# A change to a kernel

A Trainium2 kernel in raw Bass. Each change is traced through the code before it is run; then its result is given, and at the end why.

## The inputs

From the reference program:

~~~python
kernel_name = 'mk_prb_d1_jaxref_r8_3b02d2'
~~~

The reference program's inputs, by name, type and shape:

~~~text
L0_attn_hidden_states: float32 [2, 512, 512]
L0_attn_in_proj_w: float32 [18560, 512]
L0_attn_conv_w: float32 [10240, 1, 4]
L0_attn_conv_b: float32 [10240]
L0_attn_dt_bias: float32 [128]
L0_attn_A_log: float32 [128]
L0_attn_D: float32 [128]
L0_attn_norm_weight: float32 [8192]
L0_attn_out_proj_w: float32 [512, 8192]
L0_ffn_W: float32 [512, 512]
L0_ffn_b: float32 [512]
L0_ffn_A: float32 [8, 512, 16]
L0_ffn_B: float32 [8, 16, 512]
L0_ffn_p_scores: float32 [8]
~~~

## The kernel

This version passes the check below. Parts that the changes do not touch are left out, as marked.

~~~python
from contextlib import ExitStack
import concourse.bass as bass
from concourse import mybir
F32 = mybir.dt.float32
F32R = mybir.dt.float32r
BF16 = mybir.dt.bfloat16
ALU = mybir.AluOpType
ACT = mybir.ActivationFunctionType
AX_X = mybir.AxisListType.X
P = 128
BATCH = 2
SEQ = 512
T = BATCH * SEQ
HID = 512
KT = HID // P
HEADS = 128
HD = 64
NS = 128
G = 8
INTER = HEADS * HD
TAPS = 4
CH = 128
NC = SEQ // CH
TC = T // CH
TILES = INTER // P
RG = 8
KG = TILES // RG
EXPERTS, RANK = 8, 16
LN_EPS = 1e-5
RMS_EPS = 1e-5
FFN_EPS = 1e-6
CLAMP = 0.5
MASKED = -1e38
BODY = 4
ROUNDS = TILES // BODY
PAR_B, PAR_C = TILES, TILES + G
W_BIAS, W_D = TAPS, TAPS + 1
CREDIT = 2
# ... lines 39 to 42 left out
def layer_kernel(nc, x, w_pairs, w_dt, params, dt_bias, a_log, norm_w, w_out,
                 f_w, f_b, f_a, f_bm, f_p, out):
    pieces_dram = nc.dram_tensor("cs_pieces", [HEADS, 3, T], BF16, kind="Internal").ap()
    gated_dram = nc.dram_tensor("gated", [TILES, P, T], F32, kind="Internal").ap()
    ffn_dram = nc.dram_tensor("x_plus_ffn", [T, HID], F32, kind="Internal").ap()
    with ExitStack() as top:
        sems = ExitStack()
        top.enter_context(sems)
        def sem(name):
            return sems.enter_context(nc.semaphore(name))
        def alloc(stack):
            def sb(name, shape, dt=F32):
                return stack.enter_context(nc.sbuf_tensor(name, shape, dt))
            def pb(name, shape, dt=F32):
                return stack.enter_context(nc.psum_tensor(name, shape, dt))
            return sb, pb
        ffn_stored = sem("ffn_stored")
        gated_stored = [sem(f"gated_stored{b}") for b in range(BATCH)]
        with ExitStack() as front:
            sb, _ = alloc(front)
            ident = sb("ident", [P, P])
            x_hi = sb("x_hi", [P, KT, T], F32R)
            x_lo = sb("x_lo", [P, KT, T], F32R)
            par = sb("par", [P, TILES + 2 * G, 8])
            dt = sb("dt", [P, TC, HEADS])
# ... lines 68 to 90 left out
            with ExitStack() as one:
# ... lines 92 to 94 left out
                stats = sb("stats", [P, TC, 6])
                mv = sb("mv", [P, TC, 2])
                ln = sb("ln", [P, 4, TC])
                tri = sb("tri", [P, P])
                after = sb("after", [P, P])
                ones = sb("ones", [P, P])
                wd = sb("wd", [P, KT, HEADS])
# ... lines 102 to 343 left out
                    last.then_inc(whole_full, 1)
                bb.close()
            sb, pb = alloc(front)
            cb = sb("cb", [P, TC, G, CH])
            b_tok = sb("b_tok", [P, BATCH, NC - 1, G, NS])
            c_ch = sb("c_ch", [P, G, BATCH, NC - 1, CH])
            proj_bank = pb("proj_bank", [P, 2, SEQ])
            def tap_first(act, dst, b, now, done):
                act.activation(dst, proj_bank[:, b], ACT.Identity, scale=now[:, TAPS - 1:TAPS],
                               bias=now[:, W_BIAS:W_BIAS + 1]).then_inc(done, 1)
            def taps_rest(dve, dst, b, now, taps, before):
                for back in range(1, TAPS):
                    if back > 1:
                        dve.wait_ge(taps, before + back - 1)
                    dve.scalar_tensor_tensor(dst[:, back:], proj_bank[:, b, 0:SEQ - back],
                                             now[:, TAPS - 1 - back:TAPS - back], dst[:, back:],
                                             ALU.mult, ALU.add).then_inc(taps, 1)
            with ExitStack() as two:
# ... lines 362 to 370 left out
                def rounds(eng, one_group):
                    with eng.Fori(0, G // 2 - 1) as r:
                        for k in range(2):
                            one_group(r * 2 + k, k)
                    for k in range(2):
                        one_group(G - 2 + k, k)
                @block.sync
                def _(sp):
                    rounds(sp, lambda g, k: load_pair(sp, g + 2))
# ... lines 380 to 441 left out
                def _(dve):
# ... lines 443 to 448 left out
                    def keep(g, k):
                        for b in range(BATCH):
                            dve.wait_ge(turned, g * 2 + b + 1)
                            dve.tensor_scalar(b_tok[:, b, :, bass.ds(g, 1), :].rearrange("p c g n -> p c (g n)"),
                                              turn_bank[:, b, 0:(NC - 1) * CH].rearrange("p (c n) -> p c n", n=NS),
                                              1.0, None, ALU.mult).then_inc(turned_read, 1)
                        dve.wait_ge(cb_full, g + 1)
                        dve.tensor_scalar(cb[:, :, bass.ds(g, 1), :].rearrange("p c g n -> p c (g n)"),
                                          cb_bank[:].rearrange("p b (c n) -> p (b c) n", n=CH),
                                          1.0, None, ALU.mult).then_inc(cb_read, 1)
                    def both(g, k):
                        one(g + 1, 1 - k)
                        keep(g, k)
# ... lines 462 to 468 left out
                def _(pool):
                    def take(g, k):
                        for z in range(2):
                            pool.tensor_copy(par_now[:, k, z], par[:, bass.ds((PAR_B if z else PAR_C) + g, 1)].rearrange("p a w -> p (a w)")).then_inc(par_ready, 1)
                    take(0, 0)
                    take(1, 1)
                    def one(g, k):
                        split_lo(pool, g + 2, k)
                        if not isinstance(g, int) or g + 2 < G:
                            pool.wait_ge(taps, (g * 4 + 4) * (TAPS - 1))
                            take(g + 2, k)
                        pool.wait_ge(act_done, g * 4 + 2)
                        pool.tensor_copy(c_ch[:, bass.ds(g, 1)].rearrange("p g b c l -> p (g b) (c l)"),
                                         bc[:, k, 0].rearrange("p (b t) -> p b t", b=BATCH)[:, :, CH:]).then_inc(c_kept, 1)
                    rounds(pool, one)
                bb.close()
            with ExitStack() as three:
                sb, pb = alloc(three)
                hs = sb("hs", [P, 2, BATCH, SEQ])
                gate = sb("gate", [P, 2, BATCH, SEQ])
                xd = sb("xd", [P, BATCH, NC, P])
                xw = sb("xw", [P, BATCH, NC - 1, P])
                em = sb("em", [P, BATCH, NC, 2, CH])
                y = sb("y", [P, BATCH, NC, P])
                yg = sb("yg", [P, BATCH, SEQ])
                prev = sb("prev", [P, BATCH, NC - 1, P])
                seg_s = sb("seg_s", [P, 2, T], BF16)
                seg_l = sb("seg_l", [P, 2, 2, T], BF16)
                upper = sb("upper", [P, NC * CH], BF16)
                ident16 = sb("ident16", [P, P], BF16)
                par_now = sb("par_now3", [P, BODY, 8])
                seg_bank = pb("seg_bank", [P, NC, 2, CH])
                turn_bank = pb("turn_bank3", [P, NC, CH])
                diag_bank = pb("diag_bank", [P, NC, P])
                off_bank = pb("off_bank", [P, NC, P])
                state_bank = pb("state_bank", [P, NC, P])
                names = ("tap0", "taps", "hs_ready", "gate_ready", "filled", "hs_turned", "xd_ready", "xw_ready",
                         "seg_full", "exp_done", "m_ready", "states_full", "prev0", "prev_steps", "diag_full",
                         "off_full", "off_scaled", "y_ready", "y_turned", "skip_added", "gated")
                s = {n: sem("b3_" + n) for n in names}
                seg_loaded = [sem(f"seg_loaded{i}") for i in range(2)]
                consts, gate_filled, par_ready = sem("consts3"), sem("b3_gate_filled"), sem("par_ready3")
                STEPS = {"taps": TAPS - 1, "prev_steps": 4}
                def at(name, u):
                    return (u + (1 + CREDIT)) * STEPS.get(name, 1)
                def lend(eng, *owned):
                    for n in owned:
                        eng.sem_inc(s[n], CREDIT * STEPS.get(n, 1))
                def rounds(eng, tile):
                    with eng.Fori(0, ROUNDS - 1) as r:
                        for q in range(BODY):
                            tile(r * BODY + q, q, True, True)
                    for q in range(BODY):
                        t = TILES - BODY + q
                        tile(t, q, t + 1 < TILES, t + 2 < TILES)
# ... lines 524 to 526 left out
                block = bb.enter_context(nc.Block())
                @block.sync
                def _(sp):
                    sp.wait_ge(consts, 6)
                    for b in range(BATCH):
                        sp.sem_inc(gated_stored[b], 16)
                    def segments(t, slot):
                        rows = pieces_dram[bass.ds(t * 2, 2)]
                        sp.dma_start(seg_s[0:6, slot], rows.rearrange("h j n -> (h j) n")).then_inc(seg_loaded[slot], 16)
                        sp.dma_start(seg_l[6:9, slot], rows.rearrange("h j n -> j h n")).then_inc(seg_loaded[slot], 16)
                    segments(0, 0)
                    def tile(t, q, more, more2):
                        if more2:
                            load_pair(sp, t + (G + 2))
                        if more:
                            sp.wait_ge(s["seg_full"], at("seg_full", t * 2 - 1))
                            segments(t + 1, (q + 1) % 2)
                        for b in range(BATCH):
                            sp.wait_ge(s["gated"], at("gated", t * 2 + b))
                            sp.dma_start(gated_dram[bass.ds(t, 1), :, bass.ts(b, SEQ)].rearrange("a p n -> (a p) n"),
                                         yg[:, b]).then_inc(gated_stored[b], 16)
                    rounds(sp, tile)
                    for b in range(BATCH):
                        sp.wait_ge(gated_stored[b], 16 * (TILES + 1))
                @block.tensor
                def _(pe):
                    lend(pe, "filled", "hs_turned", "seg_full", "states_full", "diag_full", "off_full", "y_turned")
                    def fill(t, slot, z, b, part=None):
                        if part != 1:
                            if z == 0 and b == 0:
                                pe.wait_ge(ring["lo"], t + (G + 1))
                            if z == 0:
                                pe.wait_ge(s["gate_ready"], at("gate_ready", t * 2 + (b - 2)))
                            else:
                                pe.wait_ge(s["taps"], at("taps", t * 2 + b))
                        toks = slice(b * SEQ, (b + 1) * SEQ)
                        ks = range(KT) if part is None else range(part * KT // 2, (part + 1) * KT // 2)
                        for k in ks:
                            last = mm3(pe, proj_bank[:, b], w_hi[:, slot, z, k], w_lo[:, slot, z, k],
                                       x_hi[:, k, toks], x_lo[:, k, toks], k == 0, k == KT - 1)
                        if part != 0:
                            last.then_inc(s["filled"] if z == 0 else gate_filled, 1)
                    def turn_hs(t, q, b):
                        u = t * 2 + b
                        pe.wait_ge(s["hs_ready"], at("hs_ready", u))
                        pe.wait_ge(s["skip_added"], at("skip_added", u - 1))
                        for c in range(NC):
                            last = pe.transpose(turn_bank[:, c], hs[:, q % 2, b, bass.ts(c, CH)], ident[:])
                        last.then_inc(s["hs_turned"], 1)
                    def segs(t, q, b):
                        u = t * 2 + b
                        if b == 0:
                            pe.wait_ge(seg_loaded[q % 2], (t + (2 - q % 2)) * 16)
                        pe.wait_ge(s["exp_done"], at("exp_done", u - 1))
                        for c in range(NC):
                            if c % 2 == 0:
                                pe.matmul(seg_bank[:, c:c + 2], ident16[:], upper[:], start=True, stop=False)
                            last = pe.matmul(seg_bank[:, c], seg_s[:, q % 2, bass.ts(NC * b + c, CH)],
                                             seg_l[:, q % 2, :, bass.ts(NC * b + c, CH)], start=False, stop=c % 2 == 1)
                        last.then_inc(s["seg_full"], 1)
                    def states(t, q, b):
                        u = t * 2 + b
                        pe.wait_ge(s["xw_ready"], at("xw_ready", u))
                        pe.wait_ge(s["prev_steps"], at("prev_steps", u - 1))
                        for h in range(2):
                            for c in range(NC - 1):
                                last = pe.matmul(state_bank[:, c, bass.ts(h, HD)], b_tok[:, b, c, 2 * q + h],
                                                 xw[:, b, c, bass.ts(h, HD)], start=True, stop=True)
                        last.then_inc(s["states_full"], 1)
                    def diag(t, q, b):
                        u = t * 2 + b
                        pe.wait_ge(s["m_ready"], at("m_ready", u))
                        pe.wait_ge(s["xd_ready"], at("xd_ready", u))
                        pe.wait_ge(s["y_ready"], at("y_ready", u - 1))
                        for c in range(NC):
                            for h in range(2):
                                last = pe.matmul(diag_bank[:, c, bass.ts(h, HD)], em[:, b, c, h],
                                                 xd[:, b, c, bass.ts(h, HD)], start=True, stop=True)
                        last.then_inc(s["diag_full"], 1)
                    def off(t, q, b):
                        u = t * 2 + b
                        pe.wait_ge(s["prev_steps"], at("prev_steps", u))
                        pe.wait_ge(s["off_scaled"], at("off_scaled", u - 1))
                        for h in range(2):
                            for c in range(NC - 1):
                                last = pe.matmul(off_bank[:, c, bass.ts(h, HD)], c_ch[:, 2 * q + h, b, c],
                                                 prev[:, b, c, bass.ts(h, HD)], start=True, stop=True)
                        last.then_inc(s["off_full"], 1)
                    def turn_y(t, q, b):
                        u = t * 2 + b
                        pe.wait_ge(s["y_ready"], at("y_ready", u))
                        pe.wait_ge(s["xd_ready"], at("xd_ready", t * 2 + 1))
                        for c in range(NC):
                            last = pe.transpose(turn_bank[:, c], y[:, b, c], ident[:])
                        last.then_inc(s["y_turned"], 1)
                    pe.wait_ge(consts, 6)
                    for z in range(2):
                        for b in range(BATCH):
                            fill(0, 0, z, b)
                    def tile(t, q, more, more2):
                        slot = (q + 1) % 2
                        turn_hs(t, q, 0)
                        segs(t, q, 0)
                        if more:
                            fill(t + 1, slot, 0, 0)
                        turn_hs_second(t, q)
                        segs(t, q, 1)
                        states(t, q, 0)
                        diag(t, q, 0)
                        if more:
                            fill(t + 1, slot, 0, 1)
                        off(t, q, 0)
                        if more:
                            fill(t + 1, slot, 1, 0)
                        turn_y(t, q, 0)
                        states(t, q, 1)
                        diag(t, q, 1)
                        if more:
                            fill(t + 1, slot, 1, 1, 0)
                        off(t, q, 1)
                        if more:
                            fill(t + 1, slot, 1, 1, 1)
                        pe.wait_ge(s["skip_added"], at("skip_added", t * 2))
                        turn_y(t, q, 1)
                    def turn_hs_second(t, q):
                        u = t * 2 + 1
                        pe.wait_ge(s["hs_ready"], at("hs_ready", u))
                        pe.wait_ge(s["xd_ready"], at("xd_ready", u - 1))
                        for c in range(NC):
                            last = pe.transpose(turn_bank[:, c], hs[:, q % 2, 1, bass.ts(c, CH)], ident[:])
                        last.then_inc(s["hs_turned"], 1)
                    rounds(pe, tile)
                @block.scalar
                def _(act):
                    lend(act, "tap0", "hs_ready", "gate_ready", "exp_done", "prev0")
                    def silu_hs(t, par_t, b):
                        u = t * 2 + b
                        act.wait_ge(s["taps"], at("taps", u))
                        act.activation(hs[:, par_t, b], hs[:, par_t, b], ACT.Silu).then_inc(s["hs_ready"], 1)
                    def exps(t, b):
                        u = t * 2 + b
                        act.wait_ge(s["seg_full"], at("seg_full", u))
                        act.wait_ge(s["diag_full"], at("diag_full", u - 2))
                        act.activation(em[:, b], seg_bank[:], ACT.Exp).then_inc(s["exp_done"], 1)
                    def first_state(t, b):
                        u = t * 2 + b
                        act.wait_ge(s["states_full"], at("states_full", u))
                        act.wait_ge(s["off_full"], at("off_full", u - 2))
                        act.activation(prev[:, b, 0], state_bank[:, 0], ACT.Copy).then_inc(s["prev0"], 1)
                    for b in range(BATCH):
                        act.wait_ge(s["filled"], at("filled", b))
                        act.wait_ge(par_ready, 1)
                        tap_first(act, hs[:, 0, b], b, par_now[:, 0], s["tap0"])
                    for b in range(BATCH):
                        silu_hs(0, 0, b)
                    for b in range(BATCH):
                        act.wait_ge(gate_filled, b + 1)
                        act.activation(gate[:, 0, b], proj_bank[:, b], ACT.Silu).then_inc(s["gate_ready"], 1)
                    def tile(t, q, more, more2):
                        nxt = (q + 1) % 2
                        exps(t, 0)
                        if more2:
                            act.wait_ge(gate_filled, t * 2 + 2)
                            split_hi(act, t + (G + 2), q % 2)
                        if more:
                            tap_next(t, q, 0)
                        exps(t, 1)
                        first_state(t, 0)
                        if more:
                            tap_next(t, q, 1)
                            silu_hs(t + 1, nxt, 0)
                            silu_hs(t + 1, nxt, 1)
                            silu_gate_next(t, nxt, 0)
                        first_state(t, 1)
                        if more:
                            silu_gate_next(t, nxt, 1)
                    def tap_next(t, q, b):
                        u = t * 2 + 2 + b
                        act.wait_ge(s["filled"], at("filled", u))
                        act.wait_ge(s["skip_added"], at("skip_added", t * 2 - 2 + b))
                        act.wait_ge(par_ready, t + 2)
                        tap_first(act, hs[:, (q + 1) % 2, b], b, par_now[:, (q + 1) % BODY], s["tap0"])
                    def silu_gate_next(t, nxt, b):
                        act.wait_ge(gate_filled, t * 2 + (3 + b))
                        act.wait_ge(s["gated"], at("gated", t * 2 - 2 + b))
                        act.activation(gate[:, nxt, b], proj_bank[:, b], ACT.Silu).then_inc(s["gate_ready"], 1)
                    rounds(act, tile)
                @block.vector
                def _(dve):
                    lend(dve, "taps", "xd_ready", "m_ready", "prev_steps", "off_scaled", "y_ready", "skip_added")
                    def conv(t, q, b):
                        u = t * 2 + b
                        dve.wait_ge(s["tap0"], at("tap0", u))
                        taps_rest(dve, hs[:, q % 2, b], b, par_now[:, q % BODY], s["taps"], at("taps", u - 1))
                    def scale_hs(t, b):
                        u = t * 2 + b
                        dve.wait_ge(s["hs_turned"], at("hs_turned", u))
                        dve.wait_ge(s["diag_full"], at("diag_full", u - 2))
                        dve.wait_ge(s["xw_ready"], at("xw_ready", u - 2))
                        dve.tensor_tensor(by_head(xd[:, b]), by_head(turn_bank[:]),
                                          head(dt[:, NC * b:NC * (b + 1)], t).to_broadcast([P, NC, 2, HD]),
                                          ALU.mult).then_inc(s["xd_ready"], 1)
                    def mix(t, q, b):
                        u = t * 2 + b
                        dve.wait_ge(s["exp_done"], at("exp_done", u))
                        dve.tensor_tensor(em[:, b], em[:, b], cb[:, NC * b:NC * (b + 1), 2 * q:2 * q + 2],
                                          ALU.mult).then_inc(s["m_ready"], 1)
                    def carry(t, b):
                        u = t * 2 + b
                        dve.wait_ge(s["prev0"], at("prev0", u))
                        for c in range(1, NC - 1):
                            if c > 1:
                                dve.wait_ge(s["prev_steps"], at("prev_steps", u - 1) + 2 * (c - 1))
                            for h in range(2):
                                d = bass.ts(h, HD)
                                e = whole[:, b, c - 1, bass.ds(t * 2 + h, 1)]
                                dve.scalar_tensor_tensor(prev[:, b, c, d], prev[:, b, c - 1, d], e,
                                                         state_bank[:, c, d], ALU.mult, ALU.add).then_inc(s["prev_steps"], 1)
                    def join(t, b):
                        u = t * 2 + b
                        dve.wait_ge(s["off_full"], at("off_full", u))
                        dve.wait_ge(s["y_turned"], at("y_turned", u - 2))
                        dve.tensor_tensor(by_head(y[:, b, 1:]), by_head(off_bank[:, 0:NC - 1]),
                                          head(from_start[:, b], t).to_broadcast([P, NC - 1, 2, HD]),
                                          ALU.mult).then_inc(s["off_scaled"], 1)
                        dve.tensor_copy(y[:, b, 0], diag_bank[:, 0])
                        dve.wait_ge(s["off_scaled"], at("off_scaled", u))
                        dve.tensor_tensor(y[:, b, 1:], y[:, b, 1:], diag_bank[:, 1:], ALU.add).then_inc(s["y_ready"], 1)
                    def skip(t, q, b):
                        u = t * 2 + b
                        dve.wait_ge(s["y_turned"], at("y_turned", u))
                        dve.wait_ge(gated_stored[b], (t + 1) * 16)
                        dve.scalar_tensor_tensor(yg[:, b], hs[:, q % 2, b],
                                                 par_now[:, q, W_D:W_D + 1],
                                                 turn_bank[:].rearrange("p c l -> p (c l)"),
                                                 ALU.mult, ALU.add).then_inc(s["skip_added"], 1)
                    for b in range(BATCH):
                        conv(0, 0, b)
                    def tile(t, q, more, more2):
                        scale_hs(t, 0)
                        mix(t, q, 0)
                        if more:
                            conv(t + 1, q + 1, 0)
                        scale_hs(t, 1)
                        mix(t, q, 1)
                        carry(t, 0)
                        if more:
                            conv(t + 1, q + 1, 1)
                        join(t, 0)
                        skip(t, q, 0)
                        carry(t, 1)
                        join(t, 1)
                        skip(t, q, 1)
                    rounds(dve, tile)
                @block.gpsimd
                def _(pool):
                    pool.memset(seg_s[:], 0.0).then_inc(consts, 1)
                    pool.memset(seg_l[:], 0.0).then_inc(consts, 1)
                    pool.memset(upper[:], 0.0).then_inc(consts, 1)
                    pool.wait_ge(consts, 3)
                    pool.affine_select(out=upper[:].rearrange("p (c l) -> p c l", l=CH), in_=upper[:].rearrange("p (c l) -> p c l", l=CH),
                                       compare_op=ALU.is_ge, fill=MASKED, base=0, pattern=[[0, NC], [1, CH]], channel_multiplier=-1)
                    pool.tensor_copy(ident16[:], ident[:])
                    pool.memset(seg_s[0:9], 1.0)
                    pool.memset(seg_l[0:6, :, 1], -1.0)
                    pool.memset(seg_l[0:3, :, 0], -1.0).then_inc(consts, 1)
                    pool.wait_ge(consts, 4)
                    pool.memset(seg_l[0:3, :, 1], 0.0).then_inc(consts, 1)
                    pool.drain().then_inc(consts, 1)
                    lend(pool, "xw_ready", "gated")
                    def decay(t, b):
                        u = t * 2 + b
                        pool.wait_ge(s["xd_ready"], at("xd_ready", u))
                        pool.wait_ge(s["states_full"], at("states_full", u - 2))
                        pool.tensor_tensor(by_head(xw[:, b]), by_head(xd[:, b, 0:NC - 1]),
                                           head(to_end[:, b], t).to_broadcast([P, NC - 1, 2, HD]),
                                           ALU.mult).then_inc(s["xw_ready"], 1)
                    def gating(t, q, b):
                        u = t * 2 + b
                        pool.wait_ge(s["skip_added"], at("skip_added", u))
                        pool.wait_ge(s["gate_ready"], at("gate_ready", u))
                        pool.tensor_tensor(yg[:, b], yg[:, b], gate[:, q % 2, b], ALU.mult).then_inc(s["gated"], 1)
                    def take(t, q):
                        pool.tensor_copy(par_now[:, q % BODY], par[:, bass.ds(t, 1)].rearrange("p a w -> p (a w)")).then_inc(par_ready, 1)
                    take(0, 0)
                    take(1, 1)
                    def tile(t, q, more, more2):
                        if more2:
                            take(t + 2, q + 2)
                        decay(t, 0)
                        decay(t, 1)
                        if more2:
                            split_lo(pool, t + (G + 2), q % 2)
                        gating(t, q, 0)
                        gating(t, q, 1)
                    rounds(pool, tile)
                bb.close()
        with ExitStack() as four:
            sb, pb = alloc(four)
            OB, GB = 4, 4
# ... lines 827 to 844 left out
            LEND = 16
# ... lines 846 to 857 left out
            def _(sp):
                sp.dma_start(nw[:], norm_w).then_inc(acc_loaded, 16)
                sp.dma_start(acc[:], ffn_dram.rearrange("(c p) d -> p c d", p=P)).then_inc(acc_loaded, 16)
                def group(j, k):
                    sp.wait_ge(s4["o_lo"], at4(j * KG - 1))
                    sp.dma_start(o_raw[:], w_out[bass.ds(j, 1)].rearrange("a p k n -> (a p) k n")).then_inc(o_loaded, 16)
                    for b in range(BATCH):
                        sp.wait_ge(s4["lo"], at4(j * TC + (NC * b - NC - 1)))
                        sp.wait_ge(s4["sq"], at4(j * TC + (NC * b - NC - 1)))
                        sp.dma_start(g_raw[:, b], gated_dram[bass.ds(j * KG, KG), :, bass.ts(b, SEQ)].rearrange("k p n -> p k n")).then_inc(g_loaded[b], 16)
                groups(sp, group)
                for c in range(TC):
                    sp.wait_ge(s4["added"], at4((RG - 1) * TC + c))
                    sp.dma_start(out.rearrange("(c p) d -> p c d", p=P)[:, c], acc[:, c]).then_inc(out_stored, 16)
                sp.wait_ge(out_stored, 16 * TC)
# ... lines 873 to 944 left out
            def _(pe):
                lend4(pe, "sum_full", "out_full")
                pe.wait_ge(ready4, 1)
                def group(j, k):
                    pe.wait_ge(s4["o_lo"], at4(j * KG + (KG - 1)))
                    for c in range(TC):
                        n = j * TC + c
                        pe.wait_ge(s4["lo"], at4(n))
                        pe.wait_ge(s4["added"], at4(n - OB))
                        for i in range(KG):
                            last = mm3(pe, out_bank[:, c % OB], g_hi[:, c % GB, i], g_lo[:, c % GB, i],
                                       o_hi[:, k, i], o_lo[:, k, i], i == 0, i == KG - 1)
                        last.then_inc(s4["out_full"], 1)
                        pe.wait_ge(s4["red"], at4(n))
                        pe.wait_ge(s4["ms"], at4(n - 2))
                        pe.matmul(sum_bank[:, c % 2, 0:2], g_red[:, c % 2], one_col[:], start=True, stop=True).then_inc(s4["sum_full"], 1)
                groups(pe, group)
            bb.close()
def kernel(L0_attn_hidden_states, L0_attn_in_proj_w, L0_attn_conv_w, L0_attn_conv_b, L0_attn_dt_bias, L0_attn_A_log,
# ... lines 964 to 967 left out
    c = np.ascontiguousarray
    x = np.asarray(L0_attn_hidden_states).reshape(T, HID)
    w = np.asarray(L0_attn_in_proj_w)
    tiles = w[:INTER * 2 + 2 * G * NS].reshape(-1, P, KT, P).transpose(0, 3, 2, 1)
    gate_t, hs_t = tiles[:TILES], tiles[TILES:2 * TILES]
    b_t, c_t = tiles[2 * TILES:2 * TILES + G], tiles[2 * TILES + G:]
    pairs = np.concatenate([np.stack([c_t, b_t], axis=2), np.stack([hs_t, gate_t], axis=2)])
    w_dt = w[INTER * 2 + 2 * G * NS:].reshape(HEADS, KT, P).transpose(2, 1, 0)
    params = np.zeros((P, TILES + 2 * G, 8), w.dtype)
    params[:, :, :TAPS] = np.asarray(L0_attn_conv_w).reshape(-1, P, TAPS).transpose(1, 0, 2)
    params[:, :, W_BIAS] = np.asarray(L0_attn_conv_b).reshape(-1, P).T
    params[:, :TILES, W_D] = np.repeat(np.asarray(L0_attn_D), HD).reshape(TILES, P).T
    w_out = np.asarray(L0_attn_out_proj_w).reshape(HID, RG, KG, P).transpose(1, 3, 2, 0)
    arrays = {
        "x": x,
        "w_pairs": pairs,
        "w_dt": w_dt,
        "params": params,
        "dt_bias": np.asarray(L0_attn_dt_bias),
        "a_log": np.asarray(L0_attn_A_log),
        "norm_w": np.asarray(L0_attn_norm_weight).reshape(TILES, P).T,
        "w_out": w_out,
        "f_w": np.asarray(L0_ffn_W).reshape(HID, KT, P).transpose(2, 1, 0),
        "f_b": np.asarray(L0_ffn_b),
# ... lines 992 to 997 left out
    args = [nc.dram_tensor(k, v.shape, mybir.dt.from_np(v.dtype), kind="ExternalInput").ap() for k, v in arrays.items()]
    out = nc.dram_tensor("out", (T, HID), F32, kind="ExternalOutput").ap()
# ... lines 1000 to 1003 left out
~~~

## The check

Each version is built for the chip and then run in the instruction-level simulator with its race detector on. The run must end, and the outputs must be finite and agree with the reference within bounds. A version can fail by a data race, a semaphore race, a deadlock, NaN or inf, wrong values, a read of memory that it has not written, or a refusal by the build. The simulator fills memory that was never written with NaN and refuses most reads of bytes that still belong to an earlier tile.

## Change 1, to the kernel above

~~~diff
--- before.py
+++ after.py
@@ -30,8 +30,7 @@
 RMS_EPS = 1e-5
 FFN_EPS = 1e-6
 CLAMP = 0.5
-MASKED = -1e38
-BODY = 4
+BODY = G
 ROUNDS = TILES // BODY
 PAR_B, PAR_C = TILES, TILES + G
 W_BIAS, W_D = TAPS, TAPS + 1
@@ -61,6 +60,7 @@
         with ExitStack() as front:
             sb, _ = alloc(front)
             ident = sb("ident", [P, P])
+            tri = sb("tri", [P, P])
             x_hi = sb("x_hi", [P, KT, T], F32R)
             x_lo = sb("x_lo", [P, KT, T], F32R)
             par = sb("par", [P, TILES + 2 * G, 8])
@@ -95,7 +95,6 @@
                 stats = sb("stats", [P, TC, 6])
                 mv = sb("mv", [P, TC, 2])
                 ln = sb("ln", [P, 4, TC])
-                tri = sb("tri", [P, P])
                 after = sb("after", [P, P])
                 ones = sb("ones", [P, P])
                 wd = sb("wd", [P, KT, HEADS])
@@ -344,7 +343,7 @@
                     last.then_inc(whole_full, 1)
                 bb.close()
             sb, pb = alloc(front)
-            cb = sb("cb", [P, TC, G, CH])
+            cb = sb("cb", [P, BATCH, G, NC, CH])
             b_tok = sb("b_tok", [P, BATCH, NC - 1, G, NS])
             c_ch = sb("c_ch", [P, G, BATCH, NC - 1, CH])
             proj_bank = pb("proj_bank", [P, 2, SEQ])
@@ -453,9 +452,10 @@
                                               turn_bank[:, b, 0:(NC - 1) * CH].rearrange("p (c n) -> p c n", n=NS),
                                               1.0, None, ALU.mult).then_inc(turned_read, 1)
                         dve.wait_ge(cb_full, g + 1)
-                        dve.tensor_scalar(cb[:, :, bass.ds(g, 1), :].rearrange("p c g n -> p c (g n)"),
-                                          cb_bank[:].rearrange("p b (c n) -> p (b c) n", n=CH),
-                                          1.0, None, ALU.mult).then_inc(cb_read, 1)
+                        dve.tensor_tensor(cb[:, :, bass.ds(g, 1)].rearrange("p b g c l -> p b (g c) l"),
+                                          cb_bank[:].rearrange("p b (c l) -> p b c l", l=CH),
+                                          tri[:].rearrange("p (b c l) -> p b c l", b=1, c=1).to_broadcast([P, BATCH, NC, CH]),
+                                          ALU.mult).then_inc(cb_read, 1)
                     def both(g, k):
                         one(g + 1, 1 - k)
                         keep(g, k)
@@ -483,20 +483,19 @@
                     rounds(pool, one)
                 bb.close()
             with ExitStack() as three:
+                PAR = 4
                 sb, pb = alloc(three)
                 hs = sb("hs", [P, 2, BATCH, SEQ])
                 gate = sb("gate", [P, 2, BATCH, SEQ])
                 xd = sb("xd", [P, BATCH, NC, P])
                 xw = sb("xw", [P, BATCH, NC - 1, P])
-                em = sb("em", [P, BATCH, NC, 2, CH])
+                em = sb("em", [P, BATCH, 2, NC, CH])
                 y = sb("y", [P, BATCH, NC, P])
                 yg = sb("yg", [P, BATCH, SEQ])
                 prev = sb("prev", [P, BATCH, NC - 1, P])
                 seg_s = sb("seg_s", [P, 2, T], BF16)
                 seg_l = sb("seg_l", [P, 2, 2, T], BF16)
-                upper = sb("upper", [P, NC * CH], BF16)
-                ident16 = sb("ident16", [P, P], BF16)
-                par_now = sb("par_now3", [P, BODY, 8])
+                par_now = sb("par_now3", [P, PAR, 8])
                 seg_bank = pb("seg_bank", [P, NC, 2, CH])
                 turn_bank = pb("turn_bank3", [P, NC, CH])
                 diag_bank = pb("diag_bank", [P, NC, P])
@@ -527,7 +526,7 @@
                 block = bb.enter_context(nc.Block())
                 @block.sync
                 def _(sp):
-                    sp.wait_ge(consts, 6)
+                    sp.wait_ge(consts, 5)
                     for b in range(BATCH):
                         sp.sem_inc(gated_stored[b], 16)
                     def segments(t, slot):
@@ -551,8 +550,8 @@
                 @block.tensor
                 def _(pe):
                     lend(pe, "filled", "hs_turned", "seg_full", "states_full", "diag_full", "off_full", "y_turned")
-                    def fill(t, slot, z, b, part=None):
-                        if part != 1:
+                    def fill(t, slot, z, b, ks=range(KT)):
+                        if ks[0] == 0:
                             if z == 0 and b == 0:
                                 pe.wait_ge(ring["lo"], t + (G + 1))
                             if z == 0:
@@ -560,16 +559,15 @@
                             else:
                                 pe.wait_ge(s["taps"], at("taps", t * 2 + b))
                         toks = slice(b * SEQ, (b + 1) * SEQ)
-                        ks = range(KT) if part is None else range(part * KT // 2, (part + 1) * KT // 2)
                         for k in ks:
                             last = mm3(pe, proj_bank[:, b], w_hi[:, slot, z, k], w_lo[:, slot, z, k],
                                        x_hi[:, k, toks], x_lo[:, k, toks], k == 0, k == KT - 1)
-                        if part != 0:
+                        if ks[-1] == KT - 1:
                             last.then_inc(s["filled"] if z == 0 else gate_filled, 1)
                     def turn_hs(t, q, b):
                         u = t * 2 + b
                         pe.wait_ge(s["hs_ready"], at("hs_ready", u))
-                        pe.wait_ge(s["skip_added"], at("skip_added", u - 1))
+                        pe.wait_ge(s["xd_ready"], at("xd_ready", u - 1))
                         for c in range(NC):
                             last = pe.transpose(turn_bank[:, c], hs[:, q % 2, b, bass.ts(c, CH)], ident[:])
                         last.then_inc(s["hs_turned"], 1)
@@ -579,19 +577,15 @@
                             pe.wait_ge(seg_loaded[q % 2], (t + (2 - q % 2)) * 16)
                         pe.wait_ge(s["exp_done"], at("exp_done", u - 1))
                         for c in range(NC):
-                            if c % 2 == 0:
-                                pe.matmul(seg_bank[:, c:c + 2], ident16[:], upper[:], start=True, stop=False)
                             last = pe.matmul(seg_bank[:, c], seg_s[:, q % 2, bass.ts(NC * b + c, CH)],
-                                             seg_l[:, q % 2, :, bass.ts(NC * b + c, CH)], start=False, stop=c % 2 == 1)
+                                             seg_l[:, q % 2, :, bass.ts(NC * b + c, CH)], start=True, stop=True)
                         last.then_inc(s["seg_full"], 1)
                     def states(t, q, b):
                         u = t * 2 + b
                         pe.wait_ge(s["xw_ready"], at("xw_ready", u))
                         pe.wait_ge(s["prev_steps"], at("prev_steps", u - 1))
-                        for h in range(2):
-                            for c in range(NC - 1):
-                                last = pe.matmul(state_bank[:, c, bass.ts(h, HD)], b_tok[:, b, c, 2 * q + h],
-                                                 xw[:, b, c, bass.ts(h, HD)], start=True, stop=True)
+                        for c in range(NC - 1):
+                            last = pe.matmul(state_bank[:, c], b_tok[:, b, c, q], xw[:, b, c], start=True, stop=True)
                         last.then_inc(s["states_full"], 1)
                     def diag(t, q, b):
                         u = t * 2 + b
@@ -600,26 +594,23 @@
                         pe.wait_ge(s["y_ready"], at("y_ready", u - 1))
                         for c in range(NC):
                             for h in range(2):
-                                last = pe.matmul(diag_bank[:, c, bass.ts(h, HD)], em[:, b, c, h],
+                                last = pe.matmul(diag_bank[:, c, bass.ts(h, HD)], em[:, b, h, c],
                                                  xd[:, b, c, bass.ts(h, HD)], start=True, stop=True)
                         last.then_inc(s["diag_full"], 1)
                     def off(t, q, b):
                         u = t * 2 + b
                         pe.wait_ge(s["prev_steps"], at("prev_steps", u))
-                        pe.wait_ge(s["off_scaled"], at("off_scaled", u - 1))
-                        for h in range(2):
-                            for c in range(NC - 1):
-                                last = pe.matmul(off_bank[:, c, bass.ts(h, HD)], c_ch[:, 2 * q + h, b, c],
-                                                 prev[:, b, c, bass.ts(h, HD)], start=True, stop=True)
+                        pe.wait_ge(s["skip_added"], at("skip_added", u - 1))
+                        for c in range(NC - 1):
+                            last = pe.matmul(off_bank[:, c], c_ch[:, q, b, c], prev[:, b, c], start=True, stop=True)
                         last.then_inc(s["off_full"], 1)
                     def turn_y(t, q, b):
                         u = t * 2 + b
                         pe.wait_ge(s["y_ready"], at("y_ready", u))
-                        pe.wait_ge(s["xd_ready"], at("xd_ready", t * 2 + 1))
                         for c in range(NC):
-                            last = pe.transpose(turn_bank[:, c], y[:, b, c], ident[:])
+                            last = pe.transpose(off_bank[:, c], y[:, b, c], ident[:])
                         last.then_inc(s["y_turned"], 1)
-                    pe.wait_ge(consts, 6)
+                    pe.wait_ge(consts, 5)
                     for z in range(2):
                         for b in range(BATCH):
                             fill(0, 0, z, b)
@@ -629,7 +620,7 @@
                         segs(t, q, 0)
                         if more:
                             fill(t + 1, slot, 0, 0)
-                        turn_hs_second(t, q)
+                        turn_hs(t, q, 1)
                         segs(t, q, 1)
                         states(t, q, 0)
                         diag(t, q, 0)
@@ -642,19 +633,11 @@
                         states(t, q, 1)
                         diag(t, q, 1)
                         if more:
-                            fill(t + 1, slot, 1, 1, 0)
+                            fill(t + 1, slot, 1, 1, range(1))
                         off(t, q, 1)
                         if more:
-                            fill(t + 1, slot, 1, 1, 1)
-                        pe.wait_ge(s["skip_added"], at("skip_added", t * 2))
+                            fill(t + 1, slot, 1, 1, range(1, KT))
                         turn_y(t, q, 1)
-                    def turn_hs_second(t, q):
-                        u = t * 2 + 1
-                        pe.wait_ge(s["hs_ready"], at("hs_ready", u))
-                        pe.wait_ge(s["xd_ready"], at("xd_ready", u - 1))
-                        for c in range(NC):
-                            last = pe.transpose(turn_bank[:, c], hs[:, q % 2, 1, bass.ts(c, CH)], ident[:])
-                        last.then_inc(s["hs_turned"], 1)
                     rounds(pe, tile)
                 @block.scalar
                 def _(act):
@@ -667,7 +650,7 @@
                         u = t * 2 + b
                         act.wait_ge(s["seg_full"], at("seg_full", u))
                         act.wait_ge(s["diag_full"], at("diag_full", u - 2))
-                        act.activation(em[:, b], seg_bank[:], ACT.Exp).then_inc(s["exp_done"], 1)
+                        act.activation(em[:, b].rearrange("p h c l -> p c h l"), seg_bank[:], ACT.Exp).then_inc(s["exp_done"], 1)
                     def first_state(t, b):
                         u = t * 2 + b
                         act.wait_ge(s["states_full"], at("states_full", u))
@@ -685,27 +668,27 @@
                     def tile(t, q, more, more2):
                         nxt = (q + 1) % 2
                         exps(t, 0)
+                        if more:
+                            tap_next(t, q, 0)
+                        exps(t, 1)
+                        first_state(t, 0)
                         if more2:
                             act.wait_ge(gate_filled, t * 2 + 2)
                             split_hi(act, t + (G + 2), q % 2)
                         if more:
-                            tap_next(t, q, 0)
-                        exps(t, 1)
-                        first_state(t, 0)
-                        if more:
                             tap_next(t, q, 1)
                             silu_hs(t + 1, nxt, 0)
-                            silu_hs(t + 1, nxt, 1)
                             silu_gate_next(t, nxt, 0)
                         first_state(t, 1)
                         if more:
+                            silu_hs(t + 1, nxt, 1)
                             silu_gate_next(t, nxt, 1)
                     def tap_next(t, q, b):
                         u = t * 2 + 2 + b
                         act.wait_ge(s["filled"], at("filled", u))
                         act.wait_ge(s["skip_added"], at("skip_added", t * 2 - 2 + b))
                         act.wait_ge(par_ready, t + 2)
-                        tap_first(act, hs[:, (q + 1) % 2, b], b, par_now[:, (q + 1) % BODY], s["tap0"])
+                        tap_first(act, hs[:, (q + 1) % 2, b], b, par_now[:, (q + 1) % PAR], s["tap0"])
                     def silu_gate_next(t, nxt, b):
                         act.wait_ge(gate_filled, t * 2 + (3 + b))
                         act.wait_ge(s["gated"], at("gated", t * 2 - 2 + b))
@@ -717,7 +700,7 @@
                     def conv(t, q, b):
                         u = t * 2 + b
                         dve.wait_ge(s["tap0"], at("tap0", u))
-                        taps_rest(dve, hs[:, q % 2, b], b, par_now[:, q % BODY], s["taps"], at("taps", u - 1))
+                        taps_rest(dve, hs[:, q % 2, b], b, par_now[:, q % PAR], s["taps"], at("taps", u - 1))
                     def scale_hs(t, b):
                         u = t * 2 + b
                         dve.wait_ge(s["hs_turned"], at("hs_turned", u))
@@ -729,8 +712,10 @@
                     def mix(t, q, b):
                         u = t * 2 + b
                         dve.wait_ge(s["exp_done"], at("exp_done", u))
-                        dve.tensor_tensor(em[:, b], em[:, b], cb[:, NC * b:NC * (b + 1), 2 * q:2 * q + 2],
-                                          ALU.mult).then_inc(s["m_ready"], 1)
+                        by = em[:, b].rearrange("p h c l -> p h (c l)")
+                        dve.scalar_tensor_tensor(by, by, 1.0,
+                                                 cb[:, b, q:q + 1].rearrange("p g c l -> p g (c l)").to_broadcast([P, 2, SEQ]),
+                                                 ALU.min, ALU.mult).then_inc(s["m_ready"], 1)
                     def carry(t, b):
                         u = t * 2 + b
                         dve.wait_ge(s["prev0"], at("prev0", u))
@@ -757,22 +742,22 @@
                         dve.wait_ge(s["y_turned"], at("y_turned", u))
                         dve.wait_ge(gated_stored[b], (t + 1) * 16)
                         dve.scalar_tensor_tensor(yg[:, b], hs[:, q % 2, b],
-                                                 par_now[:, q, W_D:W_D + 1],
-                                                 turn_bank[:].rearrange("p c l -> p (c l)"),
+                                                 par_now[:, q % PAR, W_D:W_D + 1],
+                                                 off_bank[:].rearrange("p c l -> p (c l)"),
                                                  ALU.mult, ALU.add).then_inc(s["skip_added"], 1)
                     for b in range(BATCH):
                         conv(0, 0, b)
                     def tile(t, q, more, more2):
                         scale_hs(t, 0)
                         mix(t, q, 0)
+                        scale_hs(t, 1)
                         if more:
                             conv(t + 1, q + 1, 0)
-                        scale_hs(t, 1)
                         mix(t, q, 1)
                         carry(t, 0)
+                        join(t, 0)
                         if more:
                             conv(t + 1, q + 1, 1)
-                        join(t, 0)
                         skip(t, q, 0)
                         carry(t, 1)
                         join(t, 1)
@@ -782,15 +767,11 @@
                 def _(pool):
                     pool.memset(seg_s[:], 0.0).then_inc(consts, 1)
                     pool.memset(seg_l[:], 0.0).then_inc(consts, 1)
-                    pool.memset(upper[:], 0.0).then_inc(consts, 1)
-                    pool.wait_ge(consts, 3)
-                    pool.affine_select(out=upper[:].rearrange("p (c l) -> p c l", l=CH), in_=upper[:].rearrange("p (c l) -> p c l", l=CH),
-                                       compare_op=ALU.is_ge, fill=MASKED, base=0, pattern=[[0, NC], [1, CH]], channel_multiplier=-1)
-                    pool.tensor_copy(ident16[:], ident[:])
+                    pool.wait_ge(consts, 2)
                     pool.memset(seg_s[0:9], 1.0)
                     pool.memset(seg_l[0:6, :, 1], -1.0)
                     pool.memset(seg_l[0:3, :, 0], -1.0).then_inc(consts, 1)
-                    pool.wait_ge(consts, 4)
+                    pool.wait_ge(consts, 3)
                     pool.memset(seg_l[0:3, :, 1], 0.0).then_inc(consts, 1)
                     pool.drain().then_inc(consts, 1)
                     lend(pool, "xw_ready", "gated")
@@ -807,7 +788,7 @@
                         pool.wait_ge(s["gate_ready"], at("gate_ready", u))
                         pool.tensor_tensor(yg[:, b], yg[:, b], gate[:, q % 2, b], ALU.mult).then_inc(s["gated"], 1)
                     def take(t, q):
-                        pool.tensor_copy(par_now[:, q % BODY], par[:, bass.ds(t, 1)].rearrange("p a w -> p (a w)")).then_inc(par_ready, 1)
+                        pool.tensor_copy(par_now[:, q % PAR], par[:, bass.ds(t, 1)].rearrange("p a w -> p (a w)")).then_inc(par_ready, 1)
                     take(0, 0)
                     take(1, 1)
                     def tile(t, q, more, more2):
@@ -968,24 +949,32 @@
     c = np.ascontiguousarray
     x = np.asarray(L0_attn_hidden_states).reshape(T, HID)
     w = np.asarray(L0_attn_in_proj_w)
-    tiles = w[:INTER * 2 + 2 * G * NS].reshape(-1, P, KT, P).transpose(0, 3, 2, 1)
-    gate_t, hs_t = tiles[:TILES], tiles[TILES:2 * TILES]
-    b_t, c_t = tiles[2 * TILES:2 * TILES + G], tiles[2 * TILES + G:]
+    def paired(a, width):
+        return a.reshape(RG, 2, G, width, -1).transpose(0, 2, 1, 3, 4).reshape(a.shape)
+    def tiled(a):
+        return a.reshape(-1, P, KT, P).transpose(0, 3, 2, 1)
+    conv_dim = INTER + 2 * G * NS
+    gate_w, conv_w, dt_w = w[:INTER], w[INTER:INTER + conv_dim], w[INTER + conv_dim:]
+    hs_t, gate_t = tiled(paired(conv_w[:INTER], HD)), tiled(paired(gate_w, HD))
+    b_t, c_t = tiled(conv_w[INTER:INTER + G * NS]), tiled(conv_w[INTER + G * NS:])
     pairs = np.concatenate([np.stack([c_t, b_t], axis=2), np.stack([hs_t, gate_t], axis=2)])
-    w_dt = w[INTER * 2 + 2 * G * NS:].reshape(HEADS, KT, P).transpose(2, 1, 0)
-    params = np.zeros((P, TILES + 2 * G, 8), w.dtype)
-    params[:, :, :TAPS] = np.asarray(L0_attn_conv_w).reshape(-1, P, TAPS).transpose(1, 0, 2)
-    params[:, :, W_BIAS] = np.asarray(L0_attn_conv_b).reshape(-1, P).T
-    params[:, :TILES, W_D] = np.repeat(np.asarray(L0_attn_D), HD).reshape(TILES, P).T
-    w_out = np.asarray(L0_attn_out_proj_w).reshape(HID, RG, KG, P).transpose(1, 3, 2, 0)
+    w_dt = paired(dt_w, 1).reshape(HEADS, KT, P).transpose(2, 1, 0)
+    table = np.zeros((conv_dim, 8), w.dtype)
+    table[:, :TAPS] = np.asarray(L0_attn_conv_w).reshape(conv_dim, TAPS)
+    table[:, W_BIAS] = np.asarray(L0_attn_conv_b)
+    table[:INTER, W_D] = np.repeat(np.asarray(L0_attn_D), HD)
+    table[:INTER] = paired(table[:INTER], HD)
+    params = table.reshape(-1, P, 8).transpose(1, 0, 2)
+    norm_w = paired(np.asarray(L0_attn_norm_weight), HD).reshape(TILES, P).T
+    w_out = paired(np.asarray(L0_attn_out_proj_w).T, HD).reshape(RG, KG, P, HID).transpose(0, 2, 1, 3)
     arrays = {
         "x": x,
         "w_pairs": pairs,
         "w_dt": w_dt,
         "params": params,
-        "dt_bias": np.asarray(L0_attn_dt_bias),
-        "a_log": np.asarray(L0_attn_A_log),
-        "norm_w": np.asarray(L0_attn_norm_weight).reshape(TILES, P).T,
+        "dt_bias": paired(np.asarray(L0_attn_dt_bias), 1),
+        "a_log": paired(np.asarray(L0_attn_A_log), 1),
+        "norm_w": norm_w,
         "w_out": w_out,
         "f_w": np.asarray(L0_ffn_W).reshape(HID, KT, P).transpose(2, 1, 0),
         "f_b": np.asarray(L0_ffn_b),
~~~

### Trace

1. Hunks in order.
- Constants: `MASKED` goes; `BODY` 4 to `G` = 8, so `ROUNDS` = 64/8 = 8.
- `tri` moves from `one` to `front` (512 B per partition, longer lived).
- `cb` becomes `[P, BATCH, G, NC, CH]`; `keep` multiplies by `tri` while evacuating `cb_bank`.
- Stage three: `PAR = 4`; `em` becomes `[P, BATCH, 2, NC, CH]`; `upper` and `ident16` go.
- `consts` target 6 to 5. `fill` takes a `ks` range.
- `turn_hs` waits on `xd_ready`; `turn_y` uses `off_bank`; `off` waits on `skip_added`.
- `segs` loses the mask matmul; `states` and `off` do one 128-wide matmul per chunk.
- ACT and DVE tile orders change; `mix` is min then mult.
- Host: heads are permuted by `paired`.

2. Head permutation. Before, head 2t+h used group 2(t%4)+h, so head i used group i%8. `paired` reshapes to (8, 2, 8, width, -1) and swaps axes 1 and 2, so new tile rg*8+g holds heads 16rg+g and 16rg+8+g, both of group g. With `BODY` = 8, q = t%8 = g, so `b_tok[:, b, c, q]`, `c_ch[:, q, b, c]` and `cb[:, b, q:q+1]` name the right group. Permuted the same way are hs and gate weights, `dt_w`, `dt_bias`, `a_log`, the conv table, D, `norm_w` and the out-projection columns. B and C rows stay in place. Tile t=63 holds heads 119 and 127, consistent with 16*7+7 and +8. The set of heads in each block of 16 is preserved, so the grouping by `KG` = 8 tiles keeps its content.

3. Host shapes. `conv_dim` = 8192+2048 = 10240, 80 tiles, which equals `TILES + 2 * G`. `w_out`: `(INTER, HID)` paired, reshaped `(8, 8, 128, 512)`, transposed `(0, 2, 1, 3)` gives [RG, P, KG, HID], the old order. `table` gives `[P, 80, 8]`. No shape differs.

4. Is the mask the right way round? The old mask kept l - p >= 0, with s on partitions and l on the free axis of `seg_bank`. `em` is the stationary operand of `diag`, contracted over s. `tri` must be 1 for p <= l; the lines that fill it are left out. Its use beside `after` and token-partitioned `dt` fits an inclusive cumulative sum, which needs that shape, but the fill itself cannot be confirmed.

5. Does unmasked exp hurt? For s > l the exponent is positive, and could be large. `ALU.min` with 1.0 comes first, so +inf becomes 1, and the product with the zero in `cb` is 0. For s <= l the exponent is a sum of decays, at most about 0, so min leaves it. A NaN would need NaN or inf in `seg_bank`, whose inputs are finite. An inf could stand in `em` briefly if the decay over 127 tokens exceeds about 88; its size rests on input values not printed. That remains a residual risk.

6. Operand shapes. `keep`: output `[P, 2, 4, 128]`, `cb_bank` `[P, 2, 4, 128]`, `tri` broadcast to the same; one PSUM input. Three free dims already occur in `scale_hs`. `mix`: `[P, 2, 512]` on all three. `exps` writes `em` permuted as c, h, l with strides 128, 512, 1, matching `seg_bank[P, NC, 2, CH]`. `diag` reads `em[:, b, h, c]`, consistent.

7. PSUM. `seg_bank` is 4 KiB, two banks; total 2+2+1+1+1+1 = 8. Each `segs` matmul now has start=True and writes 256 columns; chunks 0 and 1 share a bank. The PSUM page of the Trainium skill says such a start clears written bits, not data; nothing in that bank accumulates afterwards, so chunk 0 survives.

8. Does `off_bank` now collide? `off(t,0)` → `off_full` → `join` reads it → `y_ready`, issued after the wait on `off_scaled` → `turn_y` writes all four slots → `y_turned` → `skip` reads 512 columns → `skip_added` → `off(t,1)` waits `skip_added` at u-1. For u=0, at(-1) = 2, met by the lent 2; for u=127 it asks for 129, reached by 2+127. The loop of handoffs is complete.

9. `turn_bank` has only `turn_hs` as writer and `scale_hs` as reader. `turn_hs(u)` waits `xd_ready` at u-1, the preceding read. The dropped `skip_added` wait on tile entry leaves `seg_bank` to `exp_done`, `proj_bank` to `gate_ready`, `state_bank` to `prev_steps`, `diag_bank` to `y_ready`; each is still waited on.

10. `consts`: two memsets make 2, the `seg_l[0:3, :, 0]` memset 3, the last memset 4, the drain 5. SP and PE wait 5.

11. `par_now` of 4 slots: Pool at tile t writes slot (t+2)%4, last used by tile t-2. Pool has already passed `gating(t-1,1)`, hence `skip_added` of tile t-1. 8%4 = 0 keeps q%4 equal to t%4 across rounds. `hs` slot (t+1)%2 is rewritten after `skip(t-1,b)`, which follows its transpose and scaling.

12. `fill(..., range(1))` meets the wait (`ks[0] == 0`) and does not increment; `range(1, KT)` does not wait, ends at 3 and increments. `off` between them writes another bank, so the accumulation in `proj_bank[:, 1]` stands.

13. Deadlock in a middle tile. DVE `scale_hs(t,1)` needs `turn_hs(t,1)`, which needs `xd_ready` 2t and `hs_ready` 2t+1 of the previous ACT tile. `conv(t+1,0)` needs `tap_next(t,0)`, after `fill(t+1,0,0)`. `mix(t,1)` needs `exps(t,1)`, next on ACT. `carry(t,0)` needs `first_state(t,0)`; `join(t,0)` needs `off(t,0)`, which needs `carry(t,0)`. `conv(t+1,1)` needs `tap_next(t,1)`, behind `split_hi`, whose printed wait 2t+2 was met in the preceding tile. `skip(t,0)` needs `turn_y(t,0)`, behind `fill(t+1,1,0)`, met by `conv(t+1,0)`. `first_state(t,1)` needs `states(t,1)`, reachable after `turn_y(t,0)`; `silu_hs(t+1,1)` behind it needs `conv(t+1,1)`, already issued. `off(t,1)` needs `skip(t,0)` and `carry(t,1)`, in that order on DVE. The last tile drops all `more` work. No cycle on printed lines; the insides of `split_hi`, `split_lo` and `load_pair` are not shown.

14. Space: stage three gains 512 B and loses 1024+256 B; stage two grows by 512 B, its total not formable.

15. Forecast: every moved handoff has a wait. The riskiest new access is `turn_y` into `off_bank`, closed by `y_ready` and by `pe.wait_ge(s["skip_added"], at("skip_added", u - 1))`. Remaining doubts are an intermediate inf before the min and the unseen fill of `tri`. A pass is expected.

Verdict before the run: it passes the check (chance of passing: 82 in 100).

### Result

The version produced NaN or inf.

~~~text
NonfiniteError: dt.float32@seg_bank_set:[[1024, 128], [1, 1024]]_acted has 42259 nonfinite elements, 32.241058349609375%
~~~

## Trying a fix

Step 5 found this. `seg_bank_set` spans 128 partitions by 1024 columns, all that `exps` reads; `_acted` is its Exp. The 42259 nonfinite elements, 32.24 percent, fit within 65024 positions with s > l. Here the mask is to precede Exp again; `ALU.min` comes too late.

~~~diff
--- before.py
+++ after.py
@@ -31,4 +31,5 @@
 FFN_EPS = 1e-6
 CLAMP = 0.5
+MASKED = -1e38
 BODY = G
 ROUNDS = TILES // BODY
@@ -496,4 +497,6 @@
                 seg_s = sb("seg_s", [P, 2, T], BF16)
                 seg_l = sb("seg_l", [P, 2, 2, T], BF16)
+                upper = sb("upper", [P, 2 * CH], BF16)
+                ident16 = sb("ident16", [P, P], BF16)
                 par_now = sb("par_now3", [P, PAR, 8])
                 seg_bank = pb("seg_bank", [P, NC, 2, CH])
@@ -527,5 +530,5 @@
                 @block.sync
                 def _(sp):
-                    sp.wait_ge(consts, 5)
+                    sp.wait_ge(consts, 6)
                     for b in range(BATCH):
                         sp.sem_inc(gated_stored[b], 16)
@@ -578,6 +581,7 @@
                         pe.wait_ge(s["exp_done"], at("exp_done", u - 1))
                         for c in range(NC):
+                            pe.matmul(seg_bank[:, c], ident16[:], upper[:], start=True, stop=False)
                             last = pe.matmul(seg_bank[:, c], seg_s[:, q % 2, bass.ts(NC * b + c, CH)],
-                                             seg_l[:, q % 2, :, bass.ts(NC * b + c, CH)], start=True, stop=True)
+                                             seg_l[:, q % 2, :, bass.ts(NC * b + c, CH)], start=False, stop=True)
                         last.then_inc(s["seg_full"], 1)
                     def states(t, q, b):
@@ -611,5 +615,5 @@
                             last = pe.transpose(off_bank[:, c], y[:, b, c], ident[:])
                         last.then_inc(s["y_turned"], 1)
-                    pe.wait_ge(consts, 5)
+                    pe.wait_ge(consts, 6)
                     for z in range(2):
                         for b in range(BATCH):
@@ -768,9 +772,13 @@
                     pool.memset(seg_s[:], 0.0).then_inc(consts, 1)
                     pool.memset(seg_l[:], 0.0).then_inc(consts, 1)
-                    pool.wait_ge(consts, 2)
+                    pool.memset(upper[:], 0.0).then_inc(consts, 1)
+                    pool.wait_ge(consts, 3)
+                    pool.affine_select(out=upper[:].rearrange("p (c l) -> p c l", l=CH), in_=upper[:].rearrange("p (c l) -> p c l", l=CH),
+                                       compare_op=ALU.is_ge, fill=MASKED, base=0, pattern=[[0, 2], [1, CH]], channel_multiplier=-1)
+                    pool.tensor_copy(ident16[:], ident[:])
                     pool.memset(seg_s[0:9], 1.0)
                     pool.memset(seg_l[0:6, :, 1], -1.0)
                     pool.memset(seg_l[0:3, :, 0], -1.0).then_inc(consts, 1)
-                    pool.wait_ge(consts, 3)
+                    pool.wait_ge(consts, 4)
                     pool.memset(seg_l[0:3, :, 1], 0.0).then_inc(consts, 1)
                     pool.drain().then_inc(consts, 1)
~~~

Adding -1e38 where s > l makes Exp return 0 there, while kept exponents stay near or below 0. Each chunk opens and closes its accumulation before the next start, so a shared bank is safe. `consts` reaches 6. The 256-column `upper` saves 512 B against the passing version, offsetting `tri`. The unseen fill of `tri` and faults hidden behind the early stop remain. Chance of passing: 86 in 100.

The patched version passed the check.

The pass confirms that a finite exponent mask ahead of Exp ends the overflow, and no second fault shows; the patched version was not run on a chip. The patch cures the fault by giving back one part of the change: the mask matmul returns, now four per `segs` call. The mask is then applied twice, which leaves `ALU.min` and the `tri` factor in `keep` nearly idle. No run tested the smaller `upper` alone.

## Why change 1 failed

The deciding rule is the check's own: "NaN or inf" is among the ways to fail, and the run shows it applied to the result of a single activation, before `mix` can run.

Before the change, the matmul of `ident16` and `upper` put `MASKED` = -1e38 into `seg_bank` where l < s, so `ACT.Exp` gave 0 there. The change drops that matmul, so `exps` takes the Exp of the bare difference, which step 5 gives as positive for s > l. Above about 88 its Exp no longer fits in fp32.

On a chip (not run) the min would turn inf into 1 and the masked `cb` would zero it, so likely only the checker objects.

The trace in hindsight. Step 5 reached the place and stopped short: it filed the inf that "could stand in `em` briefly" as a "residual risk". Its argument answers whether the output is finite, while the check also fails on an inf met on the way.

It left open whether the decay over 127 tokens exceeds 88, because the input values are not printed. The printed code pointed the other way: `MASKED = -1e38` had been added before Exp, and the new `ALU.min` against 1.0 is needed only if Exp can overflow, because the zero in `cb` already removes any finite value. Four chunks, 128 heads and distances up to 127 give many chances for one overflow, so 82 was too high.

Step 15 ranked `turn_y` into `off_bank` as the riskiest access and put the inf among the remaining doubts. The counts in steps 7, 8 and 10 hold on recount. The doubt in step 4 about `tri` is answered in part: the patched version still multiplies by it and passes, so it keeps the positions with s <= l. Whether it zeroes the others this product does not show, since the mask before Exp already makes them 0.

To carry over. When a mask moves from before an Exp to after it, check that the Exp's own result stays finite on the masked side too; a later min or a zero factor does not help where every intermediate must be finite.
